# A change to a kernel

A Trainium2 kernel in raw Bass. Each change is traced through the code before it is run; then its result is given, and at the end why.

## The inputs

From the reference program:

~~~python
kernel_name = 'mk_adj_resnorm_d4_adj_128_a78b43'
~~~

The reference program's inputs, by name, type and shape:

~~~text
x: float32 [32, 512, 128]
adj: float32 [512, 512]
L0_gnn_q: float32 [128, 128]
L0_gnn_k: float32 [128, 128]
L0_gnn_v: float32 [128, 128]
L1_gnn_Wi: float32 [128, 128]
L1_gnn_bi: float32 [128]
L1_gnn_We: float32 [256, 1]
L1_gnn_be: float32 [1]
L1_gnn_Wn: float32 [256, 128]
L1_gnn_bn: float32 [128]
L1_gnn_Wm: float32 [256, 128]
L1_gnn_bm: float32 [128]
L2_gnn_weight: float32 [3, 1, 128, 128]
L2_gnn_bias: float32 [1, 1, 128]
L3_gnn_w3_w: float32 [128, 256]
L3_gnn_w3_b: float32 [128]
L3_gnn_u3_w: float32 [128, 128]
L3_gnn_u3_b: float32 [128]
L3_gnn_w4_w: float32 [128, 256]
L3_gnn_w4_b: float32 [128]
L3_gnn_w5_w: float32 [128, 256]
L3_gnn_w5_b: float32 [128]
L3_gnn_u5_w: float32 [128, 128]
L3_gnn_u5_b: float32 [128]
~~~

## The kernel

This version passes the check below. Parts that the changes do not touch are left out, as marked.

~~~python
from contextlib import ExitStack
import concourse.bass as bass
from concourse import mybir
F32 = mybir.dt.float32
F32R = mybir.dt.float32r
ALU = mybir.AluOpType
ACT = mybir.ActivationFunctionType
AX = mybir.AxisListType
P = 128
SLOTS = 4
PAIRS = SLOTS // 2
STEPS = 5
ALPHA = 0.005
EPS = 1e-5
SCHEDULE = [
    ("x0", 11.53, 9.32, 11.59, 13.16),
    ("query", 12.11, 9.18, 7.33, 13.66),
    ("scores01", 7.8, 9.17, 10.2, 90.14),
    ("scores23", 12.33, 10.54, 12.29, 27.1),
    ("mix", 0, 17.88, 82.59, 96.73),
    ("sums0", 5.09, 104.07, 10.86, 21.56),
    ("spread0", 8.61, 35.61, 7.2, 4.27),
# ... lines 23 to 81 left out
STAGES = [(name, length) for name, length, *_ in SCHEDULE]
LAGS = {"scalar": 2, "vector": 3, "gpsimd": 4}
SLOT_LAG = 7.48
PAIR_LAG = 15.11
def elag(engine, n):
    return SCHEDULE[n][LAGS[engine]] if engine in LAGS else 0.0
TURN_AT = {}
# ... lines 89 to 102 left out
    if engine in TURN_AT:
        k = [(name, s) for name, s, _ in order].index(TURN_AT[engine])
        assert not any(behind for *_, behind in order[k:])
        order = [(name, s, 1) for name, s, _ in order[k:]] + order[:k]
    return order
def run(engine, stages, r, first=False, last=False):
    for name, s, behind in body(engine):
        if name in stages and not (first and behind) and not (last and not behind):
            stages[name](s, r - behind)
TURNED = {"x0": 1, "x1": 2, "x2": 3, "x3": 4, **{f"h{k}": 5 + k for k in range(STEPS)}}
XT = {"x0": 1, "x1": 2, "x2": 3}
XT_HI = {"x0": 1, "x1": 2, "sum": 3, "x2": 4, "x3": 5, **{f"h{k}": 6 + k for k in range(STEPS - 1)}}
XT_HIS = len(XT_HI)
GT = {"query": 1, **{f"m{k}": 2 + k for k in range(STEPS)}}
COPIED = {"xv": 1, "w_last": 2, "w": 3, "x3": 4}
NH = {"x3": 1, **{f"h{k}": 2 + k for k in range(STEPS - 1)}}
PRODUCT = {name: n + 1 for n, name in enumerate(
    ["query", "xv", "mix", "xh", "w_last", "w", "tgt", "sums1", "recv", "out1"]
    + [f"{name}{k}" for k in range(STEPS) for name in ("m", "r", "z", "hv")])}
VECTOR = {name: n + 1 for n, name in enumerate(
    ["rsum", "elu_low1", "elu1", "src_bias", "self", "elu_low2", "elu2"]
    + [f"{name}{k}" for k in range(STEPS) for name in ("rh", "update", "h")])}
POOL = {name: n + 1 for n, name in enumerate(
    ["neg_mean0", "var0", "rstd0", "shift0", "bias1", "half_sum1", "edge_sum1", "sum_lo",
     "neg_mean1", "var1", "rstd1", "shift1", "bias2", "neg_mean2", "var2", "rstd2", "shift2"]
    + [f"{name}{k}" for k in range(STEPS) for name in ("h_lo", "kept")] + ["neg_mean3", "var3", "rstd3", "shift3"])}
TURNS, XTS, GTS, NHS, COPIES, PRODUCTS, VECTORS, POOLS = map(len, (TURNED, XT, GT, NH, COPIED, PRODUCT, VECTOR, POOL))
DS = 129
NORMS = 4
WARM = {"x3": [(0, 0, 0, 14)]}
def build(nc, x, adj, q, k, v, Wi, bi, We, be, Wn, bn, Wm, bm, cheb_w, cheb_b,
          w3_w, w3_b, u3_w, u3_b, w4_w, w4_b, w5_w, w5_b, u5_w, u5_b, out):
    B, N, D = x.shape
    TILES = N // P
    ROUNDS = B // SLOTS
    SCORE_SCALE = 1.0 / (float(D) ** 0.5 * 8.0)
    assert D == P and N == TILES * P and B == ROUNDS * SLOTS
    with ExitStack() as ctx:
        def sb(name, shape, dt=F32):
            return ctx.enter_context(nc.sbuf_tensor(name, shape, dt))
        def sem(name):
            return ctx.enter_context(nc.semaphore(name))
        def sems(name, n=SLOTS):
            return [sem(f"{name}{i}") for i in range(n)]
        ident = sb("ident", [P, P])
        ones = sb("ones", [P, P])
# ... lines 149 to 151 left out
        zero_cols = sb("zero_cols", [P, TILES])
        adjT = sb("adjT", [P, TILES, N])
        adjT_hi = sb("adjT_hi", [P, TILES, N], F32R)
        adjT_lo = sb("adjT_lo", [P, TILES, N], F32R)
        edge_mask = sb("edge_mask", [P, TILES, N])
        degree = sb("degree", [P, TILES])
        dinv = sb("dinv", [P, TILES])
        neg_dinv = sb("neg_dinv", [P, TILES])
        v_sb = sb("v_sb", [P, D])
        qk_hi, qk_lo = sb("qk_hi", [P, D], F32R), sb("qk_lo", [P, D], F32R)
        Wi_hi, Wi_lo = sb("Wi_hi", [P, D], F32R), sb("Wi_lo", [P, D], F32R)
        We_sb = sb("We_sb", [P, 2])
        tgt_rows = sb("tgt_rows", [P, P])
        v_hi, v_lo = sb("v_hi", [P, D], F32R), sb("v_lo", [P, D], F32R)
        Wn1s = sb("Wn1s", [P, DS])
        Wn2 = sb("Wn2", [P, D])
        Wm_sb = sb("Wm_sb", [P, 2, D])
        C_hi, C_lo = sb("C_hi", [P, 3, D], F32R), sb("C_lo", [P, 3, D], F32R)
        G_R, G_ZR, G_HV = range(3)
        Gw_hi, Gw_lo = sb("Gw_hi", [P, 3, D], F32R), sb("Gw_lo", [P, 3, D], F32R)
        U3_hi, U3_lo = sb("U3_hi", [P, D], F32R), sb("U3_lo", [P, D], F32R)
        U5 = sb("u5T", [P, D])
        flag_cols, flag = sb("flag_cols", [P, 1]), sb("flag", [1, 1], mybir.dt.int32)
        bi_sb, bn_sb, be_sb = sb("bi_sb", [P, 1]), sb("bn_sb", [P, 1]), sb("be_sb", [P, 1])
        bm_rows, cb_rows = sb("bm_rows", [P, D]), sb("cb_rows", [P, D])
        gate_bias = sb("gate_bias", [P, 5])
        z_bias, r_bias, hv_bias = sb("z_bias", [P, 1]), sb("r_bias", [P, 1]), sb("hv_bias", [P, 1])
        def per_slot(name, shape, dt=F32):
            return [sb(f"{name}{s}", shape, dt) for s in range(SLOTS)]
        xin = per_slot("xin", [P, TILES, D])
        X_pair = [sb(f"X{i}", [P, 2, TILES, D]) for i in range(PAIRS)]
        X = [X_pair[s // 2][:, s % 2] for s in range(SLOTS)]
        xv = per_slot("xv", [P, TILES, DS])
        xT_hi, xT_lo = per_slot("xT_hi", [P, N], F32R), per_slot("xT_lo", [P, N], F32R)
        gT_hi, gT_lo = per_slot("gT_hi", [P, N], F32R), per_slot("gT_lo", [P, N], F32R)
        E_pair = [sb(f"E{i}", [P, 2, TILES, N]) for i in range(PAIRS)]
        E = [E_pair[s // 2][:, s % 2] for s in range(SLOTS)]
        S = per_slot("S", [P, 2, N])
        U = per_slot("U", [P, TILES * DS])
        xw = [U[s][:, :].rearrange("p (t d) -> p t d", d=DS) for s in range(SLOTS)]
        H = per_slot("H", [P, N])
        stat = per_slot("stat", [P, TILES, 6])
        mv = per_slot("mv", [P, TILES, 2])
        neg_mean = per_slot("neg_mean", [P, TILES])
        rstd = per_slot("rstd", [P, TILES])
        shift = per_slot("shift", [P, TILES])
        rsum = per_slot("rsum", [P, TILES])
        src_bias = per_slot("src_bias", [P, TILES])
        nh_hi = [sb(f"nh_hi{i}", [P, TILES, 2, D], F32R) for i in range(PAIRS)]
        nh_lo = [sb(f"nh_lo{i}", [P, TILES, 2, D], F32R) for i in range(PAIRS)]
        psA = [ctx.enter_context(nc.psum_tensor(f"psA{s}", [P, N], F32)) for s in range(SLOTS)]
        psB = [ctx.enter_context(nc.psum_tensor(f"psB{s}", [P, N], F32)) for s in range(SLOTS)]
# ... lines 204 to 232 left out
        product = sems("product")
# ... lines 234 to 239 left out
        copied = sems("copied")
# ... lines 241 to 244 left out
        xT_lo_ready, gT_lo_ready, nh_lo_ready = sems("xT_lo_ready"), sems("gT_lo_ready"), sems("nh_lo_ready")
# ... lines 246 to 254 left out
        lap_sum = sems("lap_sum", PAIRS)
        cheb_out = sems("cheb_out", PAIRS)
        pool_done = sems("pool_done")
        def col(w):
            return w.rearrange("(p a) -> p a", a=1)
        def rows(w):
            return w.rearrange("(a n) -> a n", a=1).partition_broadcast(P)
        xg = x.rearrange("b (p t) d -> b p t d", t=TILES)
        og = out.rearrange("b (p t) d -> b p t d", t=TILES)
        def mixed(ps):
            return ps[:, 0:2 * DS].rearrange("p (t d) -> p t d", d=DS)
        def w_tiles(ps):
            return ps[:, 0:(TILES - 1) * DS].rearrange("p (t d) -> p t d", d=DS)
        block = ctx.enter_context(nc.Block())
        @block.sync
        def _(sp):
            for s in range(SLOTS):
                sp.sem_inc(stored[s], 16)
                sp.sem_inc(residual[s], 1)
            sp.dma_start(adj_in[:, :, :], adj.rearrange("(p t) m -> p t m", t=TILES)).then_inc(s_adj, 16)
            sp.dma_start(qk_in[:, 0, :], q).then_inc(s_qk, 16)
            sp.dma_start(qk_in[:, 1, :], k).then_inc(s_qk, 16)
            for s in range(SLOTS):
                sp.dma_start(xin[s][:, :, :], xg[s]).then_inc(loaded[s], 16)
            for g, w in enumerate((w3_w, w4_w, w5_w)):
                sp.dma_start(w_in[:, g, :, :], w.rearrange("p (h d) -> p h d", h=2)).then_inc(s_gru, 16)
            sp.dma_start(u_in[:, 0, :], u3_w).then_inc(s_gru, 16)
            sp.dma_start(u_in[:, 1, :], u5_w).then_inc(s_gru, 16)
            sp.dma_start(c_in[:, :, :], cheb_w.rearrange("k a c d -> c (k a) d")).then_inc(s_cheb, 16)
            for r in range(ROUNDS):
                for s in range(SLOTS):
                    if r + 1 < ROUNDS:
                        sp.wait_ge(residual[s], NORMS * r + 2)
                        sp.dma_start(xin[s][:, :, :], xg[(r + 1) * SLOTS + s]).then_inc(loaded[s], 16)
                for s in range(SLOTS):
                    sp.wait_ge(normed[s], NORMS * (r + 1))
                    sp.dma_start(og[r * SLOTS + s], X[s]).then_inc(stored[s], 16)
            for s in range(SLOTS):
                sp.wait_ge(stored[s], 16 * (ROUNDS + 1))
        @block.gpsimd
        def _(pool):
            nc.gpsimd.memset(ident[:, :], 0.0).then_inc(s_ident0, 1)
            nc.gpsimd.memset(ones[:, :], 1.0).then_inc(s_const, 1)
            nc.gpsimd.memset(neg_half[:, :], -0.5).then_inc(s_const, 1)
            nc.gpsimd.memset(eps_cols[:, :], EPS).then_inc(s_const, 1)
            nc.gpsimd.memset(zero_cols[:, :], 0.0).then_inc(s_const, 1)
            for s in range(SLOTS):
                nc.gpsimd.memset(xv[s][:, :, D:DS], 1.0).then_inc(s_const, 1)
            pool.wait_ge(s_ident0, 1)
            nc.gpsimd.affine_select(out=ident[:, :], in_=ident[:, :], compare_op=ALU.not_equal, fill=1.0,
                                    base=0, pattern=[[-1, P]], channel_multiplier=1).then_inc(s_ident, 1)
            pool.wait_ge(s_degree, 1)
            pool.wait_ge(s_const, 4 + SLOTS)
            nc.gpsimd.tensor_tensor(dinv[:, :], degree[:, :], neg_half[:, :], ALU.pow).then_inc(s_dinv, 1)
            pool.wait_ge(s_flag_cols, 1)
            nc.gpsimd.tensor_scalar(edge_mask[:, :, :], adjT[:, :, :], 0.0, ALPHA, ALU.is_equal, ALU.mult).then_inc(s_mask, 1)
            pool.wait_ge(s_mask, 1)
            nc.gpsimd.tensor_tensor(edge_mask[:, :, :], adjT[:, :, :], edge_mask[:, :, :], ALU.add).then_inc(s_mask, 1)
            pool.wait_ge(s_small, 16 * 15)
            pool.wait_ge(s_setup, 1)
            def stage_edges(s, r):
                pool.wait_ge(edges_ready[s], 2 * TILES * (r + 1))
                nc.gpsimd.tensor_tensor(S[s][:, :, :], E[s][:, 0:2, :], E[s][:, 2:4, :], ALU.add).then_inc(pool_done[s], 1)
                pool.wait_ge(pool_done[s], POOLS * r + POOL["half_sum1"])
                nc.gpsimd.tensor_tensor(S[s][:, 0, :], S[s][:, 0, :], S[s][:, 1, :], ALU.add).then_inc(pool_done[s], 1)
            def norm(s, r, layer):
                pool.wait_ge(var_ready[s], NORMS * r + layer + 1)
                nc.gpsimd.tensor_tensor(neg_mean[s][:, :], zero_cols[:, :], mv[s][:, :, 0], ALU.subtract).then_inc(pool_done[s], 1)
                nc.gpsimd.tensor_tensor(rstd[s][:, :], mv[s][:, :, 1], eps_cols[:, :], ALU.add).then_inc(pool_done[s], 1)
                pool.wait_ge(pool_done[s], POOLS * r + POOL[f"var{layer}"])
                nc.gpsimd.tensor_tensor(rstd[s][:, :], rstd[s][:, :], neg_half[:, :], ALU.pow).then_inc(pool_done[s], 1)
                pool.wait_ge(pool_done[s], POOLS * r + POOL[f"rstd{layer}"])
                nc.gpsimd.tensor_tensor(shift[s][:, :], neg_mean[s][:, :], rstd[s][:, :], ALU.mult).then_inc(pool_done[s], 1)
            def stage_x1(s, r):
                pool.wait_ge(normed[s], NORMS * r + 1)
                pool.wait_ge(turned[s], TURNS * r + TURNED["x1"])
                nc.gpsimd.tensor_tensor(X[s], X[s],
                                        bm_rows[:, :].unsqueeze(1).to_broadcast([P, TILES, D]), ALU.add).then_inc(pool_done[s], 1)
            def stage_sums1(s, r):
                pool.wait_ge(xT_hi_ready[s], XT_HIS * r + XT_HI["sum"])
                nc.gpsimd.tensor_tensor(xT_lo[s][:, :], S[s][:, 0, :], xT_hi[s][:, :].bitcast(F32), ALU.subtract).then_inc(pool_done[s], 1)
            def stage_cheb23(s, r):
                pool.wait_ge(cheb_kept[s], TILES * (r + 1))
                nc.gpsimd.tensor_tensor(cheb_keep[s][:, :, 0:D], cheb_keep[s][:, :, 0:D],
                                        cb_rows[:, :].unsqueeze(1).to_broadcast([P, TILES, D]), ALU.add).then_inc(pool_done[s], 1)
            def stage_m(s, r, k):
                pool.wait_ge(xT_hi_ready[s], XT_HIS * r + XT_HI["x3" if k == 0 else f"h{k - 1}"])
                if k == 0:
                    pool.wait_ge(copied[s], COPIES * r + COPIED["x3"])
                nc.gpsimd.tensor_tensor(xT_lo[s][:, :], H[s][:, :], xT_hi[s][:, :].bitcast(F32), ALU.subtract).then_inc(pool_done[s], 1)
            def stage_v(s, r, k):
                pool.wait_ge(keep_done[s], STEPS * r + k + 1)
                nc.gpsimd.tensor_tensor(kept[s], kept[s], H[s][:, :], ALU.mult).then_inc(pool_done[s], 1)
            stages = {"x1": stage_x1, "edges": stage_edges, "sums1": stage_sums1,
                      "cheb23": stage_cheb23}
# ... lines 350 to 359 left out
        def _(act):
# ... lines 361 to 364 left out
            for h in range(2):
                act.dma_start(We_sb[:, h:h + 1], We[h * P:(h + 1) * P, :]).then_inc(s_small, 16)
            act.dma_start(be_sb[:, :], rows(be)).then_inc(s_small, 16)
            act.dma_start(bm_rows[:, :], rows(bm)).then_inc(s_small, 16)
            act.dma_start(cb_rows[:, :], cheb_b.rearrange("a b d -> (a b) d").partition_broadcast(P)).then_inc(s_small, 16)
            act.dma_start(v_sb[:, :], v).then_inc(s_small, 16)
            act.dma_start(Wm_sb[:, :, :], Wm.rearrange("(h p) d -> p h d", h=2)).then_inc(s_small, 16)
            act.dma_start(Wi_in, Wi).then_inc(s_cheb, 16)
# ... lines 373 to 375 left out
            act.wait_ge(s_setup, 1)
            def turn(s, r, name):
                act.wait_ge(turned[s], TURNS * r + TURNED[name])
                nc.scalar.copy(xT_hi[s][:, :], psA[s][:, :]).then_inc(xT_hi_ready[s], 1)
            def norm(s, r, layer):
                act.wait_ge(pool_done[s], POOLS * r + POOL[f"shift{layer}"])
                for t in range(TILES):
                    last = nc.scalar.activation(X[s][:, t, :], X[s][:, t, :], ACT.Identity,
                                                scale=rstd[s][:, t:t + 1], bias=shift[s][:, t:t + 1])
                last.then_inc(normed[s], 1)
            def stage_x0(s, r):
                turn(s, r, "x0")
            def stage_query(s, r):
                act.wait_ge(product[s], PRODUCTS * r + PRODUCT["query"])
                nc.scalar.copy(gT_hi[s][:, :], psB[s][:, :]).then_inc(gT_hi_ready[s], 1)
                act.wait_ge(product[s], PRODUCTS * r + PRODUCT["xv"])
                nc.scalar.copy(xv[s][:, :, 0:D], psA[s][:, :].rearrange("p (t d) -> p t d", t=TILES)).then_inc(copied[s], 1)
            def scores(s, r, tiles):
                for t in tiles:
                    ps = (psA, psB)[t % 2][s]
                    act.wait_ge(scores_ready[s], TILES * r + t + 1)
                    nc.scalar.activation(E[s][:, t, :], ps[:, :], ACT.Tanh, scale=SCORE_SCALE).then_inc(tanh_done[s], 1)
                for t in tiles:
                    act.wait_ge(tanh_done[s], TILES * r + t + 1)
                    nc.scalar.activation(E[s][:, t, :], E[s][:, t, :], ACT.Exp, scale=8.0).then_inc(exp_done[s], 1)
            def stage_scores01(s, r):
                scores(s, r, (0, 1))
            def stage_scores23(s, r):
                scores(s, r, (2, 3))
            def stage_x1(s, r):
                turn(s, r, "x1")
            def stage_xh(s, r):
                act.wait_ge(product[s], PRODUCTS * r + PRODUCT["xh"])
                nc.scalar.activation(U[s][:, 0:N], psB[s][:, :], ACT.Exp, bias=bi_sb[:, :]).then_inc(exp_done[s], 1)
            def stage_gates(s, r):
                act.wait_ge(product[s], PRODUCTS * r + PRODUCT["w_last"])
                nc.scalar.copy(xw[s][:, TILES - 1, :], psB[s][:, 0:DS]).then_inc(copied[s], 1)
                act.wait_ge(product[s], PRODUCTS * r + PRODUCT["w"])
                nc.scalar.copy(xw[s][:, 0:TILES - 1, :], w_tiles(psA[s])).then_inc(copied[s], 1)
            def stage_edges(s, r):
                act.wait_ge(vector_done[s], VECTORS * r + VECTOR["src_bias"])
                act.wait_ge(product[s], PRODUCTS * r + PRODUCT["tgt"])
                for t in range(TILES):
                    nc.scalar.activation(E[s][:, t, :], psB[s][:, :], ACT.Tanh, scale=0.5,
                                         bias=src_bias[s][:, t:t + 1]).then_inc(gate_done[s], 1)
            def stage_sums1(s, r):
                act.wait_ge(pool_done[s], POOLS * r + POOL["edge_sum1"])
                nc.scalar.copy(xT_hi[s][:, :], S[s][:, 0, :]).then_inc(xT_hi_ready[s], 1)
            def stage_self(s, r):
                act.wait_ge(product[s], PRODUCTS * r + PRODUCT["recv"])
                nc.scalar.activation(U[s][:, 0:N], psA[s][:, :], ACT.Exp, bias=bn_sb[:, :]).then_inc(exp_done[s], 1)
            def stage_x2(s, r):
                turn(s, r, "x2")
            def cheb(s, r, tiles):
                i, o = s // 2, s % 2
                for t in tiles:
                    ps = (psA, psB)[t % 2][s]
                    act.wait_ge(cheb_ready[s], TILES * r + t + 1)
                    nc.scalar.activation(nh_hi[i][:, t, o, :], ps[:, 2 * D:3 * D], ACT.Copy,
                                         scale=dinv[:, t:t + 1])
                    nc.scalar.copy(cheb_keep[s][:, t, :], ps[:, 0:2 * D]).then_inc(cheb_kept[s], 1)
            def stage_cheb01(s, r):
                cheb(s, r, (0, 1))
            def stage_cheb23(s, r):
                cheb(s, r, (2, 3))
            def stage_lap1(s, r):
                i = s // 2
                act.wait_ge(lap_ready[i], 4 * r + 2)
                for t in range(TILES):
                    act.wait_ge(lap_sum[i], TILES * r + t + 1)
                    nc.scalar.activation(nh_hi[i][:, t, :, :], keep_pair[i][:, :, t, D:2 * D], ACT.Copy,
                                         scale=dinv[:, t:t + 1]).then_inc(lap_hi_ready[i], 1)
            def stage_x3(s, r):
                i, o = s // 2, s % 2
                act.wait_ge(normed[s], NORMS * r + 3)
                nc.scalar.copy(nh_hi[i][:, :, o, :], X[s]).then_inc(nh_hi_ready[s], 1)
                act.wait_ge(turned[s], TURNS * r + TURNED["x3"])
                nc.scalar.copy(xT_hi[s][:, :], psB[s][:, :]).then_inc(xT_hi_ready[s], 1)
                nc.scalar.copy(H[s][:, :], psB[s][:, :]).then_inc(copied[s], 1)
            def stage_m(s, r, k):
                act.wait_ge(product[s], PRODUCTS * r + PRODUCT[f"m{k}"])
                nc.scalar.copy(gT_hi[s][:, :], psA[s][:, :]).then_inc(gT_hi_ready[s], 1)
            def stage_r(s, r, k):
                act.wait_ge(product[s], PRODUCTS * r + PRODUCT[f"r{k}"])
                nc.scalar.activation(r_gate[s], psB[s][:, :], ACT.Tanh, scale=0.5, bias=r_bias[:, :]).then_inc(r_done[s], 1)
            def stage_v(s, r, k):
                act.wait_ge(product[s], PRODUCTS * r + PRODUCT[f"z{k}"])
                nc.scalar.activation(z_gate[s], psB[s][:, :], ACT.Tanh, scale=0.5, bias=z_bias[:, :]).then_inc(z_done[s], 1)
                act.wait_ge(z_done[s], STEPS * r + k + 1)
                nc.scalar.activation(kept[s], z_gate[s], ACT.Copy, scale=-0.5, bias=0.5).then_inc(keep_done[s], 1)
            def stage_rh(s, r, k):
                act.wait_ge(product[s], PRODUCTS * r + PRODUCT[f"hv{k}"])
                nc.scalar.activation(h_new[s], psA[s][:, :], ACT.Tanh, bias=hv_bias[:, :]).then_inc(hv_done[s], 1)
            def stage_split(s, r, k):
                act.wait_ge(vector_done[s], VECTORS * r + VECTOR[f"h{k}"])
                nc.scalar.copy(xT_hi[s][:, :], H[s][:, :]).then_inc(xT_hi_ready[s], 1)
            def stage_t(s, r, k):
                i, o = s // 2, s % 2
                act.wait_ge(turned[s], TURNS * r + TURNED[f"h{k}"])
                nc.scalar.copy(nh_hi[i][:, :, o, :], psA[s][:, :].rearrange("p (t d) -> p t d", t=TILES)).then_inc(nh_hi_ready[s], 1)
            stages = {"x0": stage_x0, "query": stage_query, "scores01": stage_scores01, "scores23": stage_scores23,
                      "x1": stage_x1, "xh": stage_xh, "gates": stage_gates, "edges": stage_edges,
# ... lines 478 to 494 left out
        def _(dve):
            steps = [0]
            def link(instruction):
                steps[0] += 1
                instruction.then_inc(dve_step, 1)
                dve.wait_ge(dve_step, steps[0])
            def split_const(hi, lo, src):
                link(nc.vector.tensor_copy(hi, src))
                nc.vector.tensor_tensor(lo, src, hi.bitcast(F32), ALU.subtract)
# ... lines 504 to 525 left out
            split_const(Gw_hi[:, :, :], Gw_lo[:, :, :], five[:, 0:3, :])
            split_const(U3_hi[:, :], U3_lo[:, :], five[:, 4, :])
            dve.wait_ge(s_cheb, 16 * 3)
            nc.vector.tensor_tensor(c_sum[:, 0, :], c_in[:, 0, :], c_in[:, 1, :], ALU.add)
            nc.vector.scalar_tensor_tensor(out=c_sum[:, 1, :], in0=c_in[:, 2, :], scalar=4.0, in1=c_in[:, 1, :],
                                           op0=ALU.mult, op1=ALU.add)
            link(nc.vector.tensor_scalar(c_sum[:, 2, :], c_in[:, 2, :], 2.0, None, ALU.mult))
            link(nc.vector.tensor_tensor(c_sum[:, 0, :], c_sum[:, 0, :], c_in[:, 2, :], ALU.add))
            split_const(C_hi[:, :, :], C_lo[:, :, :], c_sum)
            split_const(Wi_hi[:, :], Wi_lo[:, :], Wi_in)
            nc.vector.tensor_scalar(Wn1s[:, 0:D], Wn_in, 0.5, None, ALU.mult)
            dve.wait_ge(s_small, 16 * 15)
            nc.vector.tensor_copy(Wn1s[:, D:DS], We_sb[:, 0:1])
            split_const(v_hi[:, :], v_lo[:, :], v_sb[:, :])
            dve.wait_ge(s_const, 4 + SLOTS)
            nc.vector.tensor_scalar(Wn2[:, :], Wn2[:, :], 0.5, None, ALU.mult)
            nc.vector.tensor_copy(ones_r[:, :], ones[:, :])
            nc.vector.tensor_scalar(tgt_rows[:, :], ones[:, :], We_sb[:, 1:2], None, ALU.mult)
            nc.vector.tensor_tensor(hv_bias[:, :], gate_bias[:, 2:3], gate_bias[:, 4:5], ALU.add)
            nc.vector.tensor_tensor(z_bias[:, :], gate_bias[:, 0:1], gate_bias[:, 3:4], ALU.add)
            link(nc.vector.tensor_tensor(r_bias[:, :], gate_bias[:, 1:2], gate_bias[:, 3:4], ALU.add))
            nc.vector.tensor_scalar(z_bias[:, :], z_bias[:, :], 0.5, None, ALU.mult)
            nc.vector.tensor_scalar(r_bias[:, :], r_bias[:, :], 0.5, None, ALU.mult)
            dve.wait_ge(s_dinv, 1)
            nc.vector.tensor_scalar(neg_dinv[:, :], dinv[:, :], -1.0, None, ALU.mult)
            dve.wait_ge(s_flag_sum, 1)
            nc.vector.tensor_copy(flag[:, :], psA[3][0:1, D:D + 1]).then_inc(s_flag, 1)
            dve.wait_ge(s_setup_qk, 1)
            link(nc.vector.tensor_copy(five[:, 0, :], psA[3][:, 0:D]))
            link(nc.vector.tensor_copy(qk_hi[:, :], five[:, 0, :]))
            nc.vector.tensor_tensor(qk_lo[:, :], five[:, 0, :], qk_hi[:, :].bitcast(F32), ALU.subtract).then_inc(s_setup, 1)
            dve.wait_ge(s_setup, 1)
            def lo_part(lo, src, hi):
                return nc.vector.tensor_tensor(lo, src, hi.bitcast(F32), ALU.subtract)
            def turn(s, r, name):
                dve.wait_ge(xT_hi_ready[s], XT_HIS * r + XT_HI[name])
                lo_part(xT_lo[s][:, :], psA[s][:, :], xT_hi[s][:, :]).then_inc(xT_lo_ready[s], 1)
            def spread(s, r, layer):
                dve.wait_ge(residual[s], NORMS * r + layer + 2)
                for t in range(TILES):
                    last = nc.vector.bn_stats(out=stat[s][:, t, :], in_=X[s][:, t, :])
                last.then_inc(stats_ready[s], 1)
                dve.wait_ge(stats_ready[s], NORMS * r + layer + 1)
                dve.sem_inc(aggr_begun, 1)
                for t in range(TILES):
                    last = nc.vector.bn_aggr(out=mv[s][:, t, :], in_=stat[s][:, t, :])
                last.then_inc(var_ready[s], 1)
            def stage_x0(s, r):
                turn(s, r, "x0")
            def stage_query(s, r):
                dve.wait_ge(gT_hi_ready[s], GTS * r + GT["query"])
                lo_part(gT_lo[s][:, :], psB[s][:, :], gT_hi[s][:, :]).then_inc(gT_lo_ready[s], 1)
            def scores(s, r, tiles):
                for t in tiles:
                    dve.wait_ge(exp_done[s], (TILES + 2) * r + t + 1)
                    nc.vector.tensor_tensor(E[s][:, t, :], E[s][:, t, :], adjT[:, t, :], ALU.mult).then_inc(edges_ready[s], 1)
            def stage_scores01(s, r):
                scores(s, r, (0, 1))
            def stage_scores23(s, r):
                scores(s, r, (2, 3))
            def stage_sums0(s, r):
                dve.wait_ge(product[s], PRODUCTS * r + PRODUCT["mix"])
                for o, ps in enumerate((psA, psB)):
                    last = nc.vector.reciprocal(rsum[s][:, 2 * o:2 * o + 2].unsqueeze(2), mixed(ps[s])[:, :, D:DS])
                last.then_inc(vector_done[s], 1)
                dve.wait_ge(vector_done[s], VECTORS * r + VECTOR["rsum"])
                dve.wait_ge(stored[s], 16 * (r + 1))
                for t in range(TILES):
                    last = nc.vector.scalar_tensor_tensor(out=X[s][:, t, :], in0=mixed((psA, psB)[t // 2][s])[:, t % 2, 0:D],
                                                          scalar=rsum[s][:, t:t + 1], in1=xin[s][:, t, :],
                                                          op0=ALU.mult, op1=ALU.add)
                last.then_inc(residual[s], 1)
            def stage_x1(s, r):
                turn(s, r, "x1")
            def elu(s, r, n, ps, bias, dst):
                dve.wait_ge(exp_done[s], (TILES + 2) * r + TILES + n)
                nc.vector.tensor_scalar(U[s][:, 0:N], U[s][:, 0:N], 1.0, -1.0, ALU.min, ALU.add).then_inc(vector_done[s], 1)
                dve.wait_ge(vector_done[s], VECTORS * r + VECTOR[f"elu_low{n}"])
                nc.vector.scalar_tensor_tensor(out=dst, in0=ps, scalar=bias, in1=U[s][:, 0:N],
                                               op0=ALU.add, op1=ALU.max).then_inc(vector_done[s], 1)
            def stage_xh(s, r):
                elu(s, r, 1, psB[s][:, :], bi_sb[:, :], H[s][:, :])
            def stage_gates(s, r):
                dve.wait_ge(copied[s], COPIES * r + COPIED["w"])
                nc.vector.tensor_scalar(src_bias[s][:, :].unsqueeze(2), xw[s][:, :, D:DS], be_sb[:, :], 0.5,
                                        ALU.add, ALU.mult).then_inc(vector_done[s], 1)
            def stage_edges(s, r):
                dve.wait_ge(s_mask, 2)
                for t in range(TILES):
                    dve.wait_ge(gate_done[s], TILES * r + t + 1)
                    nc.vector.scalar_tensor_tensor(out=E[s][:, t, :], in0=E[s][:, t, :], scalar=1.0, in1=edge_mask[:, t, :],
                                                   op0=ALU.add, op1=ALU.mult).then_inc(edges_ready[s], 1)
            def stage_sums1(s, r):
                dve.wait_ge(product[s], PRODUCTS * r + PRODUCT["sums1"])
                nc.vector.tensor_tensor(S[s][:, 1, :], psB[s][:, :], H[s][:, :], ALU.mult).then_inc(vector_done[s], 1)
            def stage_self(s, r):
                elu(s, r, 2, psA[s][:, :], bn_sb[:, :], U[s][:, 0:N])
            def stage_out1(s, r):
                dve.wait_ge(product[s], PRODUCTS * r + PRODUCT["out1"])
                dve.wait_ge(pool_done[s], POOLS * r + POOL["bias1"])
                nc.vector.tensor_tensor(X[s], psB[s][:, :].rearrange("p (t d) -> p t d", t=TILES), X[s],
                                        ALU.add).then_inc(residual[s], 1)
            def stage_x2(s, r):
                turn(s, r, "x2")
            def cheb(s, r, tiles):
                i, o = s // 2, s % 2
                for t in tiles:
                    ps = (psA, psB)[t % 2][s]
                    dve.wait_ge(cheb_kept[s], TILES * r + t + 1)
                    nc.vector.scalar_tensor_tensor(out=nh_lo[i][:, t, o, :], in0=ps[:, 2 * D:3 * D], scalar=dinv[:, t:t + 1],
                                                   in1=nh_hi[i][:, t, o, :].bitcast(F32),
                                                   op0=ALU.mult, op1=ALU.subtract).then_inc(cheb_lo_ready[s], 1)
            def stage_cheb01(s, r):
                cheb(s, r, (0, 1))
            def stage_cheb23(s, r):
                cheb(s, r, (2, 3))
            def half_bank(ps, t):
                return ps[:, (t % 2) * 2 * D:(t % 2 + 1) * 2 * D].rearrange("p (o d) -> p o d", o=2)
            def stage_lap1(s, r):
                i = s // 2
                for t in range(TILES):
                    dve.wait_ge(lap_ready[i], 4 * r + t // 2 + 1)
                    keep = keep_pair[i][:, :, t, D:2 * D]
                    nc.vector.scalar_tensor_tensor(out=keep, in0=half_bank(psA[2 * i + t // 2], t), scalar=neg_dinv[:, t:t + 1],
                                                   in1=keep, op0=ALU.mult, op1=ALU.add).then_inc(lap_sum[i], 1)
            def stage_lap_lo(s, r):
                i = s // 2
                for t in range(TILES):
                    dve.wait_ge(lap_hi_ready[i], TILES * r + t + 1)
                    nc.vector.scalar_tensor_tensor(out=nh_lo[i][:, t, :, :], in0=keep_pair[i][:, :, t, D:2 * D],
                                                   scalar=dinv[:, t:t + 1], in1=nh_hi[i][:, t, :, :].bitcast(F32),
                                                   op0=ALU.mult, op1=ALU.subtract).then_inc(lap_lo_ready[i], 1)
            def stage_lap2(s, r):
                i = s // 2
                for s in (2 * i, 2 * i + 1):
                    dve.wait_ge(pool_done[s], POOLS * r + POOL["bias2"])
                for t in range(TILES):
                    dve.wait_ge(lap_ready[i], 4 * r + 2 + t // 2 + 1)
                    keep = keep_pair[i][:, :, t, 0:D]
                    nc.vector.scalar_tensor_tensor(out=keep, in0=half_bank(psB[2 * i + t // 2], t), scalar=neg_dinv[:, t:t + 1],
                                                   in1=keep, op0=ALU.mult, op1=ALU.add).then_inc(cheb_out[i], 1)
            def spread2(s, r):
                dve.wait_ge(cheb_out[s // 2], TILES * (r + 1))
                nc.vector.scalar_tensor_tensor(out=X[s], in0=cheb_keep[s][:, :, 0:D], scalar=0.0,
                                               in1=X[s], op0=ALU.max, op1=ALU.add).then_inc(residual[s], 1)
                spread(s, r, 2)
            def stage_x3(s, r):
                i, o = s // 2, s % 2
                dve.wait_ge(normed[s], NORMS * r + 3)
                dve.wait_ge(nh_hi_ready[s], NHS * r + NH["x3"])
                lo_part(nh_lo[i][:, :, o, :], X[s], nh_hi[i][:, :, o, :]).then_inc(nh_lo_ready[s], 1)
            def stage_m(s, r, k):
                dve.wait_ge(gT_hi_ready[s], GTS * r + GT[f"m{k}"])
                lo_part(gT_lo[s][:, :], psA[s][:, :], gT_hi[s][:, :]).then_inc(gT_lo_ready[s], 1)
            def stage_r(s, r, k):
                dve.wait_ge(r_done[s], STEPS * r + k + 1)
                if k == 0:
                    dve.wait_ge(copied[s], COPIES * r + COPIED["x3"])
                nc.vector.scalar_tensor_tensor(out=rh[s], in0=r_gate[s], scalar=1.0, in1=H[s][:, :],
                                               op0=ALU.add, op1=ALU.mult).then_inc(vector_done[s], 1)
            def stage_rh(s, r, k):
                dve.wait_ge(hv_done[s], STEPS * r + k + 1)
                nc.vector.scalar_tensor_tensor(out=h_new[s], in0=z_gate[s], scalar=1.0, in1=h_new[s],
                                               op0=ALU.add, op1=ALU.mult).then_inc(vector_done[s], 1)
                dve.wait_ge(vector_done[s], VECTORS * r + VECTOR[f"update{k}"])
                dve.wait_ge(pool_done[s], POOLS * r + POOL[f"kept{k}"])
                nc.vector.scalar_tensor_tensor(out=H[s][:, :], in0=h_new[s], scalar=0.5, in1=kept[s],
                                               op0=ALU.mult, op1=ALU.add).then_inc(vector_done[s], 1)
            def stage_t(s, r, k):
                i, o = s // 2, s % 2
                dve.wait_ge(nh_hi_ready[s], NHS * r + NH[f"h{k}"])
                lo_part(nh_lo[i][:, :, o, :], psA[s][:, :].rearrange("p (t d) -> p t d", t=TILES),
                        nh_hi[i][:, :, o, :]).then_inc(nh_lo_ready[s], 1)
            def stage_last(s, r):
                dve.wait_ge(turned[s], TURNS * r + TURNED[f"h{STEPS - 1}"])
                nc.vector.tensor_tensor(X[s], psA[s][:, :].rearrange("p (t d) -> p t d", t=TILES), X[s],
                                        ALU.add).then_inc(residual[s], 1)
# ... lines 703 to 720 left out
        def _(pe):
            def transpose_tiles(dst, src):
                for t in range(TILES):
                    last = nc.tensor.transpose(dst[:, t * P:(t + 1) * P], src(t), ident[:, :])
                return last
            def three_pass(dst, w_hi, w_lo, m_hi, m_lo, start=True, stop=True):
                nc.tensor.matmul(dst, w_hi, m_hi, start=start, stop=False)
                nc.tensor.matmul(dst, w_hi, m_lo, start=False, stop=False)
                return nc.tensor.matmul(dst, w_lo, m_hi, start=False, stop=stop)
# ... lines 730 to 735 left out
            for m in range(TILES):
                transpose_tiles(psB[m], lambda t: adj_in[:, t, m:N:TILES]).then_inc(s_setup_turned, 1)
            pe.wait_ge(s_setup_qkT, 1)
            nc.tensor.matmul(psA[3][:, 0:D], qkT[:, 0, :], qkT[:, 1, :], start=True, stop=True).then_inc(s_setup_qk, 1)
            pe.wait_ge(s_sum, 1)
            for g in range(3):
# ... lines 742 to 746 left out
            pe.wait_ge(s_flag_cols, 1)
            nc.tensor.matmul(psA[3][0:1, D:D + 1], flag_cols[:, :], ones[:, 0:1], start=True, stop=True).then_inc(s_flag_sum, 1)
            pe.wait_ge(s_small, 16 * 15)
            pe.wait_ge(s_setup, 1)
            pe.wait_ge(s_flag, 1)
            inexact = pe.value_load(flag[0:1, 0:1])
            def keep_warm(name, s):
                for slot, bank, owner, count in WARM.get(name, ()):
                    if slot == s:
                        for _ in range(count):
                            nc.tensor.matmul((psA, psB)[bank][owner][:, :], adjT_hi[:, 0, 0:P], adjT_hi[:, 0, :],
                                             start=True, stop=True)
            def stage_x0(s, r):
                pe.wait_ge(loaded[s], 16 * r + 16)
                pe.wait_ge(residual[s], NORMS * r + 1)
                transpose_tiles(psA[s], lambda t: xin[s][:, t, :]).then_inc(turned[s], 1)
            def stage_query(s, r):
                pe.wait_ge(xT_lo_ready[s], XTS * r + XT["x0"])
                three_pass(psB[s][:, :], qk_hi[:, :], qk_lo[:, :], xT_hi[s][:, :], xT_lo[s][:, :]).then_inc(product[s], 1)
                for t in range(TILES):
                    c = slice(t * P, (t + 1) * P)
                    last = three_pass(psA[s][:, t * D:(t + 1) * D], xT_hi[s][:, c], xT_lo[s][:, c], v_hi[:, :], v_lo[:, :])
                last.then_inc(product[s], 1)
            def scores(s, r, tiles):
                for t in tiles:
                    c = slice(t * P, (t + 1) * P)
                    if t >= 2:
                        pe.wait_ge(tanh_done[s], TILES * r + t - 1)
                    three_pass((psA, psB)[t % 2][s][:, :], xT_hi[s][:, c], xT_lo[s][:, c],
                               gT_hi[s][:, :], gT_lo[s][:, :]).then_inc(scores_ready[s], 1)
            def stage_scores01(s, r):
                pe.wait_ge(gT_lo_ready[s], GTS * r + GT["query"])
                pe.wait_ge(copied[s], COPIES * r + COPIED["xv"])
                scores(s, r, (0, 1))
            def stage_scores23(s, r):
                scores(s, r, (2, 3))
            def stage_mix(s, r):
                pe.wait_ge(edges_ready[s], 2 * TILES * r + TILES)
                for n in range(TILES):
                    dst = mixed((psA, psB)[n // 2][s])[:, n % 2, :]
                    for t in range(TILES):
                        last = nc.tensor.matmul(dst, E[s][:, t, n * P:(n + 1) * P], xv[s][:, t, :], start=(t == 0), stop=(t == TILES - 1))
                last.then_inc(product[s], 1)
            def stage_x1(s, r):
                pe.wait_ge(normed[s], NORMS * r + 1)
                transpose_tiles(psA[s], lambda t: X[s][:, t, :]).then_inc(turned[s], 1)
            def stage_xh(s, r):
                pe.wait_ge(xT_lo_ready[s], XTS * r + XT["x1"])
                three_pass(psB[s][:, :], Wi_hi[:, :], Wi_lo[:, :], xT_hi[s][:, :], xT_lo[s][:, :]).then_inc(product[s], 1)
            def stage_gates(s, r):
                pe.wait_ge(vector_done[s], VECTORS * r + VECTOR["elu1"])
                t = TILES - 1
                nc.tensor.matmul(psB[s][:, 0:DS], H[s][:, t * P:(t + 1) * P], Wn1s[:, :], start=True, stop=True).then_inc(product[s], 1)
                for t in range(TILES - 1):
                    last = nc.tensor.matmul(w_tiles(psA[s])[:, t, :], H[s][:, t * P:(t + 1) * P], Wn1s[:, :], start=True, stop=True)
                last.then_inc(product[s], 1)
            def stage_edges(s, r):
                pe.wait_ge(copied[s], COPIES * r + COPIED["w_last"])
                nc.tensor.matmul(psB[s][:, :], tgt_rows[:, :], H[s][:, :], start=True, stop=True).then_inc(product[s], 1)
            def stage_agg(s, r):
                pe.wait_ge(copied[s], COPIES * r + COPIED["w"])
                pe.wait_ge(edges_ready[s], 2 * TILES * (r + 1))
                for t in range(TILES):
                    nc.tensor.matmul(psA[s][:, :], xw[s][:, t, 0:D], E[s][:, t, :], start=(t == 0), stop=False)
            def stage_sums1(s, r):
                pe.wait_ge(pool_done[s], POOLS * r + POOL["sum_lo"])
                nc.tensor.matmul(psB[s][:, :], ones_r[:, :], xT_hi[s][:, :], start=True, stop=False)
                nc.tensor.matmul(psB[s][:, :], ones_r[:, :], xT_lo[s][:, :], start=False, stop=True).then_inc(product[s], 1)
            def stage_self(s, r):
                pe.wait_ge(vector_done[s], VECTORS * r + VECTOR["self"])
                nc.tensor.matmul(psA[s][:, :], Wn2[:, :], S[s][:, 1, :], start=False, stop=True).then_inc(product[s], 1)
            def stage_out1(s, r):
                pe.wait_ge(vector_done[s], VECTORS * r + VECTOR["elu2"])
                for t in range(TILES):
                    dst, c = psB[s][:, t * D:(t + 1) * D], slice(t * P, (t + 1) * P)
                    nc.tensor.matmul(dst, U[s][:, c], Wm_sb[:, 0, :], start=True, stop=False)
                    last = nc.tensor.matmul(dst, H[s][:, c], Wm_sb[:, 1, :], start=False, stop=True)
                last.then_inc(product[s], 1)
            def stage_x2(s, r):
                pe.wait_ge(normed[s], NORMS * r + 2)
                transpose_tiles(psA[s], lambda t: X[s][:, t, :]).then_inc(turned[s], 1)
            def cheb(s, r, tiles):
                for t in tiles:
                    c = slice(t * P, (t + 1) * P)
                    if t >= 2:
                        pe.wait_ge(cheb_lo_ready[s], TILES * r + t - 1)
                    three_pass((psA, psB)[t % 2][s][:, 0:3 * D], xT_hi[s][:, c], xT_lo[s][:, c],
                               C_hi[:, :, :].rearrange("p g d -> p (g d)"), C_lo[:, :, :].rearrange("p g d -> p (g d)")).then_inc(cheb_ready[s], 1)
            def stage_cheb01(s, r):
                pe.wait_ge(xT_lo_ready[s], XTS * r + XT["x2"])
                cheb(s, r, (0, 1))
            def stage_cheb23(s, r):
                cheb(s, r, (2, 3))
            def lap(i, ps, exact):
                for t in range(TILES):
                    dst = ps[2 * i + t // 2][:, (t % 2) * 2 * D:(t % 2 + 1) * 2 * D]
# ... lines 843 to 852 left out
            def stage_lap1(s, r, exact):
                pe.wait_ge(cheb_lo_ready[s - 1], TILES * (r + 1))
                pe.wait_ge(cheb_lo_ready[s], TILES * (r + 1))
                lap(s // 2, psA, exact)
            def stage_lap2(s, r, exact):
                pe.wait_ge(lap_lo_ready[s // 2], TILES * (r + 1))
                lap(s // 2, psB, exact)
            def stage_x3(s, r):
                keep_warm("x3", s)
                pe.wait_ge(normed[s], NORMS * r + 3)
                transpose_tiles(psB[s], lambda t: X[s][:, t, :]).then_inc(turned[s], 1)
            def stage_m(s, r, k, exact):
                i, o = s // 2, s % 2
                pe.wait_ge(nh_lo_ready[s], NHS * r + NH["x3" if k == 0 else f"h{k - 1}"])
                for m in range(TILES):
                    hi, lo = nh_hi[i][:, m, o, :], nh_lo[i][:, m, o, :]
                    nc.tensor.matmul(psA[s][:, :], hi, adjT_hi[:, m, :], start=(m == 0), stop=False)
                    last = nc.tensor.matmul(psA[s][:, :], lo, adjT_hi[:, m, :], start=False, stop=(exact and m == TILES - 1))
                    if not exact:
                        last = nc.tensor.matmul(psA[s][:, :], hi, adjT_lo[:, m, :], start=False, stop=(m == TILES - 1))
                last.then_inc(product[s], 1)
            def stage_uh(s, r, k):
                if k > 0:
                    pe.wait_ge(z_done[s], STEPS * r + k)
                else:
                    pe.wait_ge(copied[s], COPIES * r + COPIED["x3"])
                pe.wait_ge(pool_done[s], POOLS * r + POOL[f"h_lo{k}"])
                three_pass(psB[s][:, :], U3_hi[:, :], U3_lo[:, :], xT_hi[s][:, :], xT_lo[s][:, :], stop=False)
            def stage_r(s, r, k):
                pe.wait_ge(gT_lo_ready[s], GTS * r + GT[f"m{k}"])
                three_pass(psB[s][:, :], Gw_hi[:, G_R, :], Gw_lo[:, G_R, :], gT_hi[s][:, :], gT_lo[s][:, :], start=False).then_inc(product[s], 1)
            def stage_v(s, r, k):
                three_pass(psA[s][:, :], Gw_hi[:, G_HV, :], Gw_lo[:, G_HV, :], gT_hi[s][:, :], gT_lo[s][:, :], stop=False)
                pe.wait_ge(r_done[s], STEPS * r + k + 1)
                nc.tensor.matmul(psB[s][:, :], Gw_hi[:, G_ZR, :], gT_hi[s][:, :], start=False, stop=False, skip_group_check=True)
                nc.tensor.matmul(psB[s][:, :], Gw_hi[:, G_ZR, :], gT_lo[s][:, :], start=False, stop=False, skip_group_check=True)
                nc.tensor.matmul(psB[s][:, :], Gw_lo[:, G_ZR, :], gT_hi[s][:, :], start=False, stop=True,
                                 skip_group_check=True).then_inc(product[s], 1)
            def stage_rh(s, r, k):
                pe.wait_ge(vector_done[s], VECTORS * r + VECTOR[f"rh{k}"])
                nc.tensor.matmul(psA[s][:, :], U5[:, :], rh[s], start=False, stop=True).then_inc(product[s], 1)
            def stage_t(s, r, k):
                pe.wait_ge(vector_done[s], VECTORS * r + VECTOR[f"h{k}"])
                transpose_tiles(psA[s], lambda t: H[s][:, t * P:(t + 1) * P]).then_inc(turned[s], 1)
# ... lines 897 to 917 left out
_INS = ["x", "adj", "L0_gnn_q", "L0_gnn_k", "L0_gnn_v", "L1_gnn_Wi", "L1_gnn_bi", "L1_gnn_We", "L1_gnn_be",
# ... lines 919 to 921 left out
def kernel(**inputs):
# ... lines 923 to 928 left out
    for name in _INS:
        a = _np.ascontiguousarray(inputs[name])
        arrays[f"in_{name}"] = a
        args.append(nc.dram_tensor(f"in_{name}", a.shape, _mybir.dt.from_np(a.dtype), kind="ExternalInput").ap())
    shape = _np.shape(inputs["x"])
    args.append(nc.dram_tensor("out_0", shape, _mybir.dt.float32, kind="ExternalOutput").ap())
# ... lines 935 to 938 left out
~~~

## The check

Each version is built for the chip and then run in the instruction-level simulator with its race detector on. The run must end, and the outputs must be finite and agree with the reference within bounds. A version can fail by a data race, a semaphore race, a deadlock, NaN or inf, wrong values, a read of memory that it has not written, or a refusal by the build. The simulator fills memory that was never written with NaN and refuses most reads of bytes that still belong to an earlier tile.

## Change 1, to the kernel above

~~~diff
--- before.py
+++ after.py
@@ -114,7 +114,7 @@
 XT_HI = {"x0": 1, "x1": 2, "sum": 3, "x2": 4, "x3": 5, **{f"h{k}": 6 + k for k in range(STEPS - 1)}}
 XT_HIS = len(XT_HI)
 GT = {"query": 1, **{f"m{k}": 2 + k for k in range(STEPS)}}
-COPIED = {"xv": 1, "w_last": 2, "w": 3, "x3": 4}
+COPIED = {"x0": 1, "xv": 2, "w_last": 3, "w": 4, "x3": 5}
 NH = {"x3": 1, **{f"h{k}": 2 + k for k in range(STEPS - 1)}}
 PRODUCT = {name: n + 1 for n, name in enumerate(
     ["query", "xv", "mix", "xh", "w_last", "w", "tgt", "sums1", "recv", "out1"]
@@ -128,6 +128,7 @@
     + [f"{name}{k}" for k in range(STEPS) for name in ("h_lo", "kept")] + ["neg_mean3", "var3", "rstd3", "shift3"])}
 TURNS, XTS, GTS, NHS, COPIES, PRODUCTS, VECTORS, POOLS = map(len, (TURNED, XT, GT, NH, COPIED, PRODUCT, VECTOR, POOL))
 DS = 129
+DW = 130
 NORMS = 4
 WARM = {"x3": [(0, 0, 0, 14)]}
 def build(nc, x, adj, q, k, v, Wi, bi, We, be, Wn, bn, Wm, bm, cheb_w, cheb_b,
@@ -161,9 +162,7 @@
         qk_hi, qk_lo = sb("qk_hi", [P, D], F32R), sb("qk_lo", [P, D], F32R)
         Wi_hi, Wi_lo = sb("Wi_hi", [P, D], F32R), sb("Wi_lo", [P, D], F32R)
         We_sb = sb("We_sb", [P, 2])
-        tgt_rows = sb("tgt_rows", [P, P])
-        v_hi, v_lo = sb("v_hi", [P, D], F32R), sb("v_lo", [P, D], F32R)
-        Wn1s = sb("Wn1s", [P, DS])
+        Wn1s = sb("Wn1s", [P, DW])
         Wn2 = sb("Wn2", [P, D])
         Wm_sb = sb("Wm_sb", [P, 2, D])
         C_hi, C_lo = sb("C_hi", [P, 3, D], F32R), sb("C_lo", [P, 3, D], F32R)
@@ -187,8 +186,8 @@
         E_pair = [sb(f"E{i}", [P, 2, TILES, N]) for i in range(PAIRS)]
         E = [E_pair[s // 2][:, s % 2] for s in range(SLOTS)]
         S = per_slot("S", [P, 2, N])
-        U = per_slot("U", [P, TILES * DS])
-        xw = [U[s][:, :].rearrange("p (t d) -> p t d", d=DS) for s in range(SLOTS)]
+        U = per_slot("U", [P, TILES * DW])
+        xw = [U[s][:, :].rearrange("p (t d) -> p t d", d=DW) for s in range(SLOTS)]
         H = per_slot("H", [P, N])
         stat = per_slot("stat", [P, TILES, 6])
         mv = per_slot("mv", [P, TILES, 2])
@@ -264,7 +263,7 @@
         def mixed(ps):
             return ps[:, 0:2 * DS].rearrange("p (t d) -> p t d", d=DS)
         def w_tiles(ps):
-            return ps[:, 0:(TILES - 1) * DS].rearrange("p (t d) -> p t d", d=DS)
+            return ps[:, 0:(TILES - 1) * DW].rearrange("p (t d) -> p t d", d=DW)
         block = ctx.enter_context(nc.Block())
         @block.sync
         def _(sp):
@@ -385,6 +384,7 @@
                 last.then_inc(normed[s], 1)
             def stage_x0(s, r):
                 turn(s, r, "x0")
+                nc.scalar.copy(H[s][:, :], psA[s][:, :]).then_inc(copied[s], 1)
             def stage_query(s, r):
                 act.wait_ge(product[s], PRODUCTS * r + PRODUCT["query"])
                 nc.scalar.copy(gT_hi[s][:, :], psB[s][:, :]).then_inc(gT_hi_ready[s], 1)
@@ -409,7 +409,7 @@
                 nc.scalar.activation(U[s][:, 0:N], psB[s][:, :], ACT.Exp, bias=bi_sb[:, :]).then_inc(exp_done[s], 1)
             def stage_gates(s, r):
                 act.wait_ge(product[s], PRODUCTS * r + PRODUCT["w_last"])
-                nc.scalar.copy(xw[s][:, TILES - 1, :], psB[s][:, 0:DS]).then_inc(copied[s], 1)
+                nc.scalar.copy(xw[s][:, TILES - 1, :], psB[s][:, 0:DW]).then_inc(copied[s], 1)
                 act.wait_ge(product[s], PRODUCTS * r + PRODUCT["w"])
                 nc.scalar.copy(xw[s][:, 0:TILES - 1, :], w_tiles(psA[s])).then_inc(copied[s], 1)
             def stage_edges(s, r):
@@ -535,12 +535,10 @@
             split_const(Wi_hi[:, :], Wi_lo[:, :], Wi_in)
             nc.vector.tensor_scalar(Wn1s[:, 0:D], Wn_in, 0.5, None, ALU.mult)
             dve.wait_ge(s_small, 16 * 15)
-            nc.vector.tensor_copy(Wn1s[:, D:DS], We_sb[:, 0:1])
-            split_const(v_hi[:, :], v_lo[:, :], v_sb[:, :])
+            nc.vector.tensor_copy(Wn1s[:, D:DW], We_sb[:, :])
             dve.wait_ge(s_const, 4 + SLOTS)
             nc.vector.tensor_scalar(Wn2[:, :], Wn2[:, :], 0.5, None, ALU.mult)
             nc.vector.tensor_copy(ones_r[:, :], ones[:, :])
-            nc.vector.tensor_scalar(tgt_rows[:, :], ones[:, :], We_sb[:, 1:2], None, ALU.mult)
             nc.vector.tensor_tensor(hv_bias[:, :], gate_bias[:, 2:3], gate_bias[:, 4:5], ALU.add)
             nc.vector.tensor_tensor(z_bias[:, :], gate_bias[:, 0:1], gate_bias[:, 3:4], ALU.add)
             link(nc.vector.tensor_tensor(r_bias[:, :], gate_bias[:, 1:2], gate_bias[:, 3:4], ALU.add))
@@ -607,7 +605,7 @@
                 elu(s, r, 1, psB[s][:, :], bi_sb[:, :], H[s][:, :])
             def stage_gates(s, r):
                 dve.wait_ge(copied[s], COPIES * r + COPIED["w"])
-                nc.vector.tensor_scalar(src_bias[s][:, :].unsqueeze(2), xw[s][:, :, D:DS], be_sb[:, :], 0.5,
+                nc.vector.tensor_scalar(src_bias[s][:, :].unsqueeze(2), xw[s][:, :, D:D + 1], be_sb[:, :], 0.5,
                                         ALU.add, ALU.mult).then_inc(vector_done[s], 1)
             def stage_edges(s, r):
                 dve.wait_ge(s_mask, 2)
@@ -763,9 +761,10 @@
             def stage_query(s, r):
                 pe.wait_ge(xT_lo_ready[s], XTS * r + XT["x0"])
                 three_pass(psB[s][:, :], qk_hi[:, :], qk_lo[:, :], xT_hi[s][:, :], xT_lo[s][:, :]).then_inc(product[s], 1)
-                for t in range(TILES):
-                    c = slice(t * P, (t + 1) * P)
-                    last = three_pass(psA[s][:, t * D:(t + 1) * D], xT_hi[s][:, c], xT_lo[s][:, c], v_hi[:, :], v_lo[:, :])
+                pe.wait_ge(copied[s], COPIES * r + COPIED["x0"])
+                for t in range(TILES):
+                    last = nc.tensor.matmul(psA[s][:, t * D:(t + 1) * D], H[s][:, t * P:(t + 1) * P], v_sb[:, :],
+                                            start=True, stop=True)
                 last.then_inc(product[s], 1)
             def scores(s, r, tiles):
                 for t in tiles:
@@ -796,13 +795,13 @@
             def stage_gates(s, r):
                 pe.wait_ge(vector_done[s], VECTORS * r + VECTOR["elu1"])
                 t = TILES - 1
-                nc.tensor.matmul(psB[s][:, 0:DS], H[s][:, t * P:(t + 1) * P], Wn1s[:, :], start=True, stop=True).then_inc(product[s], 1)
+                nc.tensor.matmul(psB[s][:, 0:DW], H[s][:, t * P:(t + 1) * P], Wn1s[:, :], start=True, stop=True).then_inc(product[s], 1)
                 for t in range(TILES - 1):
                     last = nc.tensor.matmul(w_tiles(psA[s])[:, t, :], H[s][:, t * P:(t + 1) * P], Wn1s[:, :], start=True, stop=True)
                 last.then_inc(product[s], 1)
             def stage_edges(s, r):
-                pe.wait_ge(copied[s], COPIES * r + COPIED["w_last"])
-                nc.tensor.matmul(psB[s][:, :], tgt_rows[:, :], H[s][:, :], start=True, stop=True).then_inc(product[s], 1)
+                pe.wait_ge(copied[s], COPIES * r + COPIED["w"])
+                transpose_tiles(psB[s], lambda t: xw[s][:, t, D + 1:D + 2].to_broadcast([P, P])).then_inc(product[s], 1)
             def stage_agg(s, r):
                 pe.wait_ge(copied[s], COPIES * r + COPIED["w"])
                 pe.wait_ge(edges_ready[s], 2 * TILES * (r + 1))
~~~

### Trace

1. The diff, hunk by hunk.
- `COPIED` gains `"x0": 1`, so `xv` to `x3` become 2 to 5 and `COPIES` becomes 5.
- `DW = 130` is new.
- `tgt_rows`, `v_hi` and `v_lo` go. `Wn1s` is `[P, 130]`.
- `U` is `[P, 4 * 130]`, and `xw` and `w_tiles` step by 130.
- ScalarE `stage_x0` adds a copy `psA[s]` to `H[s]` that increments `copied[s]`.
- ScalarE `stage_gates` copies 130 columns of `psB[s]`.
- The VectorE setup copies both columns of `We_sb` into `Wn1s[:, 128:130]`. It drops the `v` split with its `link`, and the `tgt_rows` product.
- VectorE `stage_gates` reads column `D:D + 1`.
- TensorE `stage_query` waits `copied` for `x0`, then forms `xv` with plain fp32 matmuls of `H[s]` and `v_sb`.
- TensorE `stage_gates` writes 130 columns. `stage_edges` waits `copied` for `w` and transposes a broadcast column into `psB[s]`.

2. Counts of `copied[s]`. ScalarE increments once in `stage_x0`, once in `stage_query`, twice in `stage_gates` and once in `stage_x3`, which is 5 per round. Round 0 gives x0=1, xv=2, w_last=3, w=4, x3=5. Round 1 gives 6 to 10, and any round r gives 5r+1 to 5r+5. All printed waits use the names, so they follow. All increments come from ScalarE's FIFO queue, so no wait can be met by a foreign increment.

3. Shapes. `w_tiles` covers 3 * 130 = 390 columns, which is 1560 bytes of a 2048-byte bank. Tile 2 ends at column 390. `U` has 520 columns, and its uses `U[s][:, 0:N]` take 512. `psB[s][:, 0:130]` matches `xw[s][:, 3, :]`, columns 390 to 519. Growth is 16 bytes per slot, and the removed buffers free more than that.

4. Does the transpose give the old target row? The old product gave `out[i, n] = sum_p We[128+p] * H[p, n]` for every i. Now `Wn1s[:, 129]` is `We_sb[:, 1]`, so `xw[s][j, t, 129]` is that sum for column n = 128t+j. Broadcasting it along 128 columns and transposing puts it in every partition at column 128t+j. The values agree. The later `scale=0.5` is unchanged, and `src_bias` still reads column 128. The step of 0 is in a later dimension, and dim 0 still steps one row, as the Trainium skill's SBUF page asks of an operand.

5. Are `xw` and `psB` ordered for that transpose? `wait_ge(copied[s], COPIES * r + COPIED["w"])` comes after both ScalarE copies, so all four tiles are written and the 130-column read of `psB[s]` is finished. The next writer of `U[s]` is ScalarE `stage_self`, behind `product` "recv", which TensorE issues after the transposes. This closes.

6. Does the removed `link` leave a hazard in the setup? The neighbours write `Wn1s[:, 0:D]`, `Wn1s[:, D:DW]`, `Wn2`, `ones_r` and the biases. None reads what the removed pair wrote. The later `link` on `r_bias` still stands before the in-place halving. `We_sb` is behind `s_small` at 240. `Wn2`'s first write is in lines left out. `v_sb` is read by TensorE after its own `pe.wait_ge(s_small, 16 * 15)`, so its bytes have landed.

7. Can the new write of `H[s]` hit a late reader of the previous round? TensorE `stage_x0` waits `residual[s]` at 4r+1. For r=0 the SyncE's initial increment supplies 1. For r=1 the value 5 needs `stage_last` of round 0, which waits `turned` for `h4`, that is, the last transpose out of `H[s]`. GpSimd's `kept4` read precedes `h4` through `pool_done`. ScalarE then waits `turned` "x0". The write is ordered.

8. Does `H[s]` survive until TensorE has read it? The next writer is VectorE's `elu` for `xh`, behind `exp_done`, behind `product` "xh", behind the `xv` matmuls on TensorE. The new write itself is waited for at `copied` x0. This closes too.

9. Is the overwrite of `psA[s]` by the `xv` matmuls safe? TensorE first waits `xT_lo_ready` for x0, which ends VectorE's read, and then `copied` x0, which ends ScalarE's second read. Each of the four outputs is one group with `start=True, stop=True` in its own 128 columns, so clearing the bits of the bank harms no open accumulation.

10. What happens on `psA[s]` between the two ScalarE copies and VectorE? ScalarE runs `turn`: `nc.scalar.copy(xT_hi[s][:, :], psA[s][:, :]).then_inc(xT_hi_ready[s], 1)`, then at once the new `nc.scalar.copy(H[s][:, :], psA[s][:, :])`. VectorE `turn` waits only `xT_hi_ready[s]` at `XT_HI["x0"]` = 1 in round 0 (XT_HIS * r + 1 later), then runs `lo_part(xT_lo[s][:, :], psA[s][:, :], ...)`. The increment that releases VectorE is attached to the first copy, and the second copy is next on ScalarE's queue with no wait. Both then stream 512 columns, all 128 partitions, of the same bank. Nothing orders them: VectorE does not wait `copied` x0, and ScalarE does not wait `xT_lo_ready`.

11. Is a read against a read harmless? The Trainium skill's PSUM page says no: any two different engines on one bank and quadrant at once raise `PSUM_COLLISION`, ScalarE read with VectorE read included, and the colliding readers mostly get wrong data. Comparable places are arranged otherwise. In `cheb`, VectorE waits `cheb_kept`, attached to the second ScalarE read of the bank. In `stage_x3`, the second ScalarE copy of `psB[s]` meets no VectorE reader, since GpSimd takes the low part from `H[s]`. The new pair is the one printed overlap of its kind, and it recurs for each slot and round.

12. Could it deadlock? TensorE's new wait needs ScalarE `stage_x0`, which needs only `turned` x0, issued earlier by TensorE. The order in `body` is partly left out, but the dependency adds no backward edge within a slot.

13. Weighing. Values, counts, lifetimes of `H` and `U`, and shapes all hold. The fault is the unordered access of `psA[s]` by ScalarE's `H` copy and VectorE's `lo_part`, met first in round 0, slot 0. The remaining doubt is whether the detector counts two reads of one bank. The forecast is a PSUM bank conflict.

Verdict before the run: it fails with a data race (chance of passing: 36 in 100).

### Result

The version failed with a data race.

~~~text
PsumBankConflict: PSUM bank conflict (core 0): DVE READ(psA0) and the earlier Activation READ(psA0) both use PSUM bank 0, partitions 0-31, and nothing orders them: the earlier instruction is Activation instruction #19 and engine DVE is only synchronized with Activation instructions through #18.
Prior Instruction I-2164 : ACT TensorCopy out=[dt.float32@H0_set:[[512, 128], [1, 512]]] in=[dt.float32@psA0_set:[[512, 128], [1, 512]]]  update:S[copied0]++1
Current Instruction I-7055 : DVE TensorTensor wait:S[xT_hi_ready0]>=1 out=[dt.float32r@xT_lo0_set:[[512, 128], [1, 512]]] in=[dt.float32@psA0_set:[[512, 128], [1, 512]], dt.float32@xT_hi0_set:[[512, 128], [1, 512]]] op=AluOpType.subtract  update:S[xT_lo_ready0]++1
~~~

## Trying a fix

Step 10 found this: DVE I-7055 waits only `xT_hi_ready0` >= 1, while the Activation copy I-2164, which increments `copied0`, still reads `psA0`, bank 0. The repair makes VectorE's `stage_x0` wait `copied` x0; `x1` and `x2` have no second ScalarE read.

~~~diff
--- before.py
+++ after.py
@@ -570,4 +570,5 @@
                 last.then_inc(var_ready[s], 1)
             def stage_x0(s, r):
+                dve.wait_ge(copied[s], COPIES * r + COPIED["x0"])
                 turn(s, r, "x0")
             def stage_query(s, r):
~~~

VectorE's `lo_part` now follows both ScalarE reads of `psA[s]`. The next increment of `copied[s]`, xv, follows TensorE's product, which needs `xT_lo_ready` and hence this wait, so the count 5r+1 cannot race. ScalarE's second copy needs nothing from VectorE beyond what the first copy needs, so no cycle arises. What remains is a fault hidden so far, in the broadcast transpose or in setup scratch that may share bytes with `H[s]` in the left-out lines; both seem unlikely. Chance of passing: 86 in 100.

The patched version passed the check.

The run confirms that waiting for the second ScalarE read before `lo_part` cures the fault in the simulator; the patched version was not run on a chip. All parts of the change stay. What it gives up is that the query product, which needs `xT_lo_ready[s]`, now also waits for the `H` copy, so TensorE's own later wait for `copied` x0 adds no order. No other printed place needs mending.

## Why change 1 failed

The rule comes from the Trainium skill's PSUM page: two engines may not use one bank and quadrant at once, two reads included. It measured status 1004 and mostly wrong data for such ScalarE and VectorE reads, so overlapping reads would harm a chip (not run). Before the change, the next ScalarE read of the bank, in `stage_query`, came behind `product`, which TensorE raises only after waiting `xT_lo_ready`.

The trace in hindsight. The forecast was right, and step 10 decided it.

Step 11's page rule holds, and the result settles step 13's doubt whether the checker counts two reads. Step 12 rests partly on the left-out order in `body`, and step 6 leaves the first write of `Wn2` to lines left out. The deciding step needs neither. The patched version also supports steps 2 to 6 in the simulator.

To carry over. When a change adds a second ScalarE read of a PSUM bank behind the one whose increment releases VectorE, check that this read and VectorE's access to the same quadrants are ordered, in either direction, even if both engines only read. Here VectorE waits for the last ScalarE read.
